# A change to a kernel

A Trainium2 kernel in Tile. Each change is traced through the code before it is run; then its result is given, and at the end why.

## The inputs

From the reference program:

~~~python
kernel_name = 'mk_adaln_ffn_d2_seqx_r4_bd91c2'
~~~

The reference program's inputs, by name, type and shape:

~~~text
x: float32 [128, 64, 1024]
cond_128: float32 [128, 128]
fside_S_0: float32 [64]
L0_cond_W0: float32 [128, 128]
L0_cond_b0: float32 [128]
L0_cond_W1: float32 [128, 128]
L0_cond_b1: float32 [128]
L0_cond_W2: float32 [128, 8]
L0_cond_b2: float32 [8]
L0_cond_weight: float32 [8, 64, 64, 1]
L0_cond_bias_k: float32 [8, 64]
L0_ffn_W_base: float32 [1024, 1024]
L0_ffn_b_base: float32 [1024]
L0_ffn_W_gate: float32 [8, 1024]
L0_ffn_W_thr: float32 [1, 1024]
L0_ffn_b_thr: float32 [1]
L0_ffn_A: float32 [8, 16, 1024]
L0_ffn_B: float32 [8, 1024, 16]
L1_cond_weight: float32 [64, 16, 9]
L1_cond_c_weight: float32 [64, 128]
L1_ffn_gate_w: float32 [8, 1024]
L1_ffn_base_w: float32 [1024, 1024]
L1_ffn_base_b: float32 [1024]
L1_ffn_lora_A: float32 [8, 16, 1024]
L1_ffn_lora_B: float32 [8, 1024, 16]
~~~

## The kernel

This version passes the check below.

~~~python
from contextlib import ExitStack
import concourse.bass as bass
import concourse.tile as tile
from concourse import mybir
from concourse.masks import make_identity
from concourse._compat import with_exitstack
F32 = mybir.dt.float32
FR = mybir.dt.float32r
U32 = mybir.dt.uint32
AF = mybir.ActivationFunctionType
ALU = mybir.AluOpType
AX = mybir.AxisListType
PSUM = bass.MemoryType.PSUM
DRAM = bass.MemoryType.DRAM
P = 128
H = 1024
KC = H // P
KH = KC // 2
NBLK = 64
NSUP = NBLK // 2
E = 8
ER = 128
NG = ER + 10
CUT = {
    "a": (290, ((NG, 0, 152), (0, 152, 442)), 0),
    "b": (292, ((0, 442, 732), (0, 732, H)), 580),
}
NR = 292
NCOL = 2 * 290 + 2 * 292
PIECE = 98
LPIECE = 97
@with_exitstack
def two_layers(
    ctx: ExitStack,
    tc: tile.TileContext,
    x: bass.AP,
    chain: bass.AP,
    rows: bass.AP,
    mixwb: bass.AP,
    w0a: bass.AP,
    w0b: bass.AP,
    bias0: bass.AP,
    lb0: bass.AP,
    toep: bass.AP,
    w1a: bass.AP,
    w1b: bass.AP,
    bias1: bass.AP,
    lb1: bass.AP,
    out: bass.AP,
):
    nc = tc.nc
    const = ctx.enter_context(tc.tile_pool(name="const", bufs=1))
    dram = ctx.enter_context(tc.tile_pool(name="dram", bufs=1, space=DRAM))
    wa_pool = ctx.enter_context(tc.tile_pool(name="wa", bufs=1))
    xin = ctx.enter_context(tc.tile_pool(name="xin", bufs=2))
    half = ctx.enter_context(tc.tile_pool(name="half", bufs=1))
    small = ctx.enter_context(tc.tile_pool(name="small", bufs=2))
    res = ctx.enter_context(tc.tile_pool(name="res", bufs=2))
    ps_m = ctx.enter_context(tc.tile_pool(name="ps_m", bufs=2, space=PSUM))
    ps_c = ctx.enter_context(tc.tile_pool(name="ps_c", bufs=6, space=PSUM))
    def psm(name):
        return ps_m.tile([P, 512], F32, name=name, tag="m")
    def psc(name):
        return ps_c.tile([P, 512], F32, name=name, tag="c")
    start = tc.tile_pool(name="start", bufs=1)
    startup = start.__enter__()
    warm = startup.tile([P, 512], mybir.dt.bfloat16, name="warm")
    nc.vector.memset(warm, 0.0)
    hot = startup.tile([P, 1], F32, name="hot")
    nc.scalar.activation(hot, warm[:, 0:1], AF.Gelu)
    chain_sb = startup.tile([P, 3 * P + E + 64 + 2], F32, name="chain_sb")
    nc.sync.dma_start(out=chain_sb, in_=chain)
    mixwb_sb = startup.tile([P, 64 * 65], F32, name="mixwb_sb")
    nc.gpsimd.memset(mixwb_sb[:, 0 : 32 * 65], 0.0)
    nc.vector.memset(mixwb_sb[:, 32 * 65 :], 0.0)
    for q in range(4):
        nc.sync.dma_start(out=mixwb_sb[0:E, q * 1040 : (q + 1) * 1040], in_=mixwb[:, q * 1040 : (q + 1) * 1040])
    attT = startup.tile([P, P], F32, name="attT")
    nc.vector.memset(attT, 0.0)
    rows_sb = startup.tile([P, E + 64], F32, name="rows_sb")
    nc.scalar.dma_start(out=rows_sb, in_=rows[0 : E + 64].partition_broadcast(P))
    bthr_sb = const.tile([P, 1], F32, name="bthr_sb")
    nc.scalar.dma_start(out=bthr_sb, in_=rows[E + 64 :].partition_broadcast(P))
    cond_sb, cW0_sb, cW1_sb, cW2_sb, cwT_sb, cb0_sb, cb1_sb = (
        chain_sb[:, c0:c1]
        for c0, c1 in (
            (0, P), (P, 2 * P), (2 * P, 3 * P), (3 * P, 3 * P + E), (3 * P + E, 3 * P + E + 64),
            (3 * P + E + 64, 3 * P + E + 65), (3 * P + E + 65, 3 * P + E + 66),
        )
    )
    cb2_sb, fs_sb = rows_sb[:, 0:E], rows_sb[:, E : E + 64]
    mixw_sb, mixb_sb = mixwb_sb[:, 0 : 64 * 64], mixwb_sb[:, 64 * 64 :]
    ident = const.tile([P, P], F32, name="ident")
    make_identity(nc, ident)
    iota = const.tile([P, E], F32, name="iota")
    nc.gpsimd.iota(iota, pattern=[[1, E]], base=0, channel_multiplier=0, allow_small_or_imprecise_dtypes=True)
    diag = const.tile([P, 8, P], F32, name="diag", tag="toep")
    nc.gpsimd.memset(diag[:, 0:4], 0.0)
    nbthr = const.tile([P, 1], F32, name="nbthr")
    nc.vector.tensor_scalar_mul(nbthr, bthr_sb, -1.0)
    def xtile(name, slot):
        return xin.tile([P, 8 * (P + 1)], F32, name=name, tag=f"x{slot}")
    def load_x(i):
        t = xtile(f"x_{i}", i // 2 % 2)
        nc.sync.dma_start(out=t[:, 0:H], in_=x[i])
        return t[:, 0:H]
    def split(t, raw, c):
        nc.scalar.copy(t[:, 0, c], raw)
        nc.vector.tensor_sub(t[:, 1, c], raw, t[:, 0, c].bitcast(F32))
    class Weights:
        SUMS = {5: (0, 1), 6: (3, 5), 7: (3, 0), 4: (2, 6)}
        def __init__(self, src, layer, g):
            self.src, self.layer, self.g = src, layer, g
            self.n = CUT[g][0]
            self.w = {}
            self.raw = {}
        def __getitem__(self, p):
            return self.w[p]
        def alloc(self, pool, ps=range(1, 8)):
            for p in ps:
                self.w[p] = pool.tile(
                    [P, 2, KH, self.n], FR, name=f"w{self.layer}{self.g}{p}", tag=f"w{self.g}{p}"
                )
        def load(self, ks, room, q0=0):
            nq = room.shape[2]
            for i, k in enumerate(ks):
                nc.sync.dma_start(out=room[:, i], in_=self.src[k][:, q0 : q0 + nq])
            for q in range(nq):
                self.raw[(1, 0, 3, 2)[q0 + q], ks] = room[:, :, q]
        def sum(self, p, ks, room=None, eng=nc.gpsimd):
            a, b = self.SUMS[p]
            if room is None:
                room = self.raw[a if p == 4 else b, ks]
            eng.tensor_sub(room, self.raw[a, ks], self.raw[b, ks])
            self.raw[p, ks] = room
        def move(self, p, ks, room):
            nc.scalar.copy(room, self.raw[p, ks])
            self.raw[p, ks] = room
        def split(self, p, ks):
            split(self.w[p], self.raw[p, ks], slice(ks[0], ks[-1] + 1))
    class Lora:
        def __init__(self, src, name):
            self.src, self.name = src, name
        def alloc(self):
            self.t = const.tile([P, 2, NCOL], FR, name=self.name, tag="lora")
        def load(self):
            self.alloc()
            for g in "ab":
                n, _, off = CUT[g]
                for d in range(2):
                    c = slice(off + d * n, off + d * n + n)
                    r = res.tile([P, NR], F32, name=f"{self.name}{off}_{d}", tag="c11", bufs=2)
                    nc.sync.dma_start(out=r[:, 0:n], in_=self.src[:, c])
                    split(self.t, r[:, 0:n], c)
    class Ahead:
        def __init__(self):
            self.room = diag[:, 4:8].rearrange("p k c -> p (k c)")
            self.w = {
                (g, p): dram.tile([P, 2, KH * CUT[g][0]], F32, name=f"wd{g}{p}") for g in "ab" for p in range(1, 8)
            }
            self.lora = dram.tile([P, 2, NCOL], F32, name="lorad")
            self.steps = self.all()
        def slot(self, i, m=PIECE, k=1):
            v = self.room[:, i * PIECE : (i + k) * PIECE]
            return v[:, 0:m] if k == 1 else v.rearrange("p (k c) -> p k c", k=k)[:, :, 0:m]
        def split(self, s, dst, c0, m):
            hi, lo = self.slot(3, m), self.slot(4, m)
            nc.vector.tensor_copy(hi.bitcast(FR), s)
            nc.vector.tensor_sub(lo.bitcast(FR), s, hi)
            nc.sync.dma_start(out=dst[:, :, c0 : c0 + m], in_=self.slot(3, m, 2))
        def all(self):
            for g, src in (("a", w1a), ("b", w1b)):
                width = KH * CUT[g][0]
                for u in range(src.shape[0]):
                    c0 = u * PIECE
                    m = min(PIECE, width - c0)
                    s0, s1, s2 = (self.slot(i, m) for i in range(3))
                    def split(p, s):
                        self.split(s, self.w[g, p], c0, m)
                    nc.sync.dma_start(out=self.slot(0, m, 3), in_=src[u][:, 0:3, 0:m])
                    yield
                    split(1, s0)
                    nc.gpsimd.tensor_sub(s0, s1, s0)
                    yield
                    split(5, s0)
                    nc.gpsimd.tensor_sub(s1, s2, s1)
                    nc.gpsimd.tensor_sub(s0, s2, s0)
                    yield
                    split(3, s2)
                    nc.sync.dma_start(out=s2, in_=src[u][:, 3, 0:m])
                    yield
                    split(7, s1)
                    yield
                    split(6, s0)
                    yield
                    split(2, s2)
                    nc.gpsimd.tensor_sub(s0, s2, s0)
                    yield
                    split(4, s0)
            for u in range(0, NCOL, 3 * LPIECE):
                nc.sync.dma_start(
                    out=self.slot(0, LPIECE, 3), in_=lb1[:, u : u + 3 * LPIECE].rearrange("p (k c) -> p k c", k=3)
                )
                for i in range(3):
                    yield
                    self.split(self.slot(i, LPIECE), self.lora, u + i * LPIECE, LPIECE)
        def step(self):
            next(self.steps, None)
        def fetch(self, W, pool, p):
            W.alloc(pool, (p,))
            nc.gpsimd.dma_start(out=W[p], in_=self.w[W.g, p].rearrange("p h (k c) -> p h k c", k=KH))
        def fetch_lora(self, B):
            B.alloc()
            nc.gpsimd.dma_start(out=B.t, in_=self.lora)
    def bias_row(src, name):
        t = const.tile([P, H], F32, name=name, tag="bias")
        nc.scalar.dma_start(out=t, in_=src.partition_broadcast(P))
        return t
    order = tc.manual_schedule()
    order.__enter__()
    def spin(name, n):
        t = psc(name)
        for _ in range(n):
            nc.tensor.matmul(t, lhsT=warm[:, 0:P], rhs=warm, start=True, stop=True)
    W0a = Weights(w0a, 0, "a")
    W0b = Weights(w0b, 0, "b")
    W1a = Weights(w1a, 1, "a")
    W1b = Weights(w1b, 1, "b")
    W0a.alloc(wa_pool)
    K01, K23 = (0, 1), (2, 3)
    for ks in (K01, K23):
        W0a.load(ks, startup.tile([P, 2, 4, W0a.n], F32, name=f"st0a{ks[0]}"))
    xs = {t: load_x(t) for t in (1, 0)}
    queue = [(p, ks) for p in (1, 2, 3, 6, 7, 5, 4) for ks in (K01, K23)]
    def fill(n):
        for _ in range(min(n, len(queue))):
            W0a.split(*queue.pop(0))
    spin("spin0", 8)
    hid = psm("hid0")
    nc.tensor.matmul(hid[:, 0:P], lhsT=cW0_sb, rhs=cond_sb, start=True, stop=True)
    h1 = startup.tile([P, P], F32, name="h1")
    nc.scalar.activation(h1, hid[:, 0:P], AF.Gelu, bias=cb0_sb)
    spin("spin1", 1)
    hid = psm("hid1")
    nc.tensor.matmul(hid[:, 0:P], lhsT=cW1_sb, rhs=h1, start=True, stop=True)
    h2 = startup.tile([P, P], F32, name="h2")
    nc.scalar.activation(h2, hid[:, 0:P], AF.Gelu, bias=cb1_sb)
    nc.scalar.activation(hot, h2[:, 0:1], AF.Exp)
    spin("spin2", 1)
    lg_ps = psm("lg_ps")
    nc.tensor.matmul(lg_ps[:, 0:E], lhsT=h2, rhs=cW2_sb, start=True, stop=True)
    spin("spin3", 6)
    lg = startup.tile([P, E], F32, name="lg")
    nc.vector.tensor_add(lg, lg_ps[:, 0:E], cb2_sb)
    nmx = startup.tile([P, 1], F32, name="nmx0")
    nc.vector.tensor_reduce(nmx, lg, AX.X, ALU.max, negate=True)
    fill(1)
    att = startup.tile([P, E], F32, name="att")
    asum = startup.tile([P, 1], F32, name="asum")
    nc.scalar.activation(att, lg, AF.Exp, bias=nmx, accum_out=asum)
    arec = startup.tile([P, 1], F32, name="arec")
    nc.vector.reciprocal(arec, asum)
    nc.vector.tensor_scalar_mul(att, att, arec)
    fill(1)
    at_ps = psm("at_ps")
    nc.tensor.transpose(at_ps[0:E, 0:P], att, ident)
    nc.vector.tensor_copy(attT[0:E], at_ps[0:E, 0:P])
    spin("spin4", 2)
    ab_ps = psm("ab_ps")
    nc.tensor.matmul(ab_ps[:, 0:64], lhsT=attT, rhs=mixb_sb, start=True, stop=True)
    ab = startup.tile([P, 64], F32, name="ab")
    nc.vector.tensor_copy(ab, ab_ps[:, 0:64])
    aggb = dram.tile([NBLK, P], F32, name="aggb")
    nc.scalar.dma_start(out=aggb.rearrange("n (b o) -> (n b) o", b=2), in_=ab)
    for ks in (K01, K23):
        W0a.sum(5, ks)
        W0a.sum(6, ks, startup.tile([P, 2, W0a.n], F32, name=f"ts0a{ks[0]}"))
    agg = startup.tile([P, 64, 64], F32, name="agg")
    av = agg.rearrange("b i o -> b (i o)")
    for q in range(8):
        mp = psc(f"mp_{q}")
        nc.tensor.matmul(mp, lhsT=attT, rhs=mixw_sb[:, q * 512 : (q + 1) * 512], start=True, stop=True)
        if q % 2:
            nc.vector.tensor_copy(av[:, q * 512 : (q + 1) * 512], mp)
        else:
            nc.scalar.copy(av[:, q * 512 : (q + 1) * 512], mp)
        if q % 2:
            fill(1)
    cx_ps = psm("cx_ps")
    nc.tensor.matmul(cx_ps[:, 0:64], lhsT=cond_sb, rhs=cwT_sb, start=True, stop=True)
    spin("spin5", 8)
    cx = startup.tile([P, 64], F32, name="cx")
    nc.vector.tensor_add(cx, cx_ps[:, 0:64], fs_sb)
    ctxb = dram.tile([NBLK, P], F32, name="ctxb")
    for t in (1, 0):
        for b in range(2):
            nc.sync.dma_start(
                out=diag[64 * b : 64 * b + 64, t, 64 * b : 64 * b + 64], in_=agg[2 * t + b : 2 * t + b + 1]
            )
    aggd = dram.tile([P, 64, 64], F32, name="aggd")
    nc.sync.dma_start(out=aggd, in_=agg)
    nc.scalar.dma_start(out=ctxb.rearrange("n (b o) -> (n b) o", b=2), in_=cx)
    for p in (7, 4):
        for ks in (K01, K23):
            W0a.sum(p, ks)
    fill(4)
    x1 = [dram.tile([P, KC, P], F32, name=f"x1_{i}", tag=f"x1_{i}") for i in range(NBLK)]
    SLOT = {"A21": "ta", "A22": "tb", "A12": "tb", "S1": "tc", "A11": "td"}
    class Tokens:
        def __init__(self, name):
            self.name = name
            self.op = {}
            self.t = {}
        def new(self, p):
            self.t[p] = half.tile([P, KH, P], F32, name=f"{p}_{self.name}", tag=SLOT[p])
        def load_ab(self, t, pool=None):
            i = 2 * self.j + t
            self.ab[t] = (pool or res).tile([P, P], F32, name=f"ab{t}_{self.name}", tag=f"ab{t if pool else 0}", bufs=1)
            nc.sync.dma_start(out=self.ab[t], in_=self.rows[i].partition_broadcast(P))
        def parts(self, p):
            h = half.tile([P, KH, P], FR, name=f"h{p}_{self.name}", tag="h" + p)
            nc.scalar.copy(h, self.t[p])
            l = half.tile([P, KH, P], FR, name=f"l{p}_{self.name}", tag="l" + p)
            nc.vector.tensor_sub(l, self.t[p], h.bitcast(F32))
            self.op[p] = (h, l)
        def s1(self, eng=nc.gpsimd):
            self.new("S1")
            eng.tensor_add(self.t["S1"], self.t["A21"], self.t["A22"])
        def s2(self):
            self.t["S2"] = t = self.t["A11"]
            nc.vector.tensor_sub(t, self.t["S1"], t)
        def s3(self):
            self.t["S3"] = t = self.t["A21"]
            nc.vector.tensor_sub(t, self.t["A11"], t)
        def s4(self):
            self.t["S4"] = t = self.t["A12"]
            nc.vector.tensor_sub(t, t, self.t["S2"])
        def all(self, fill):
            self.block(0, 0)
            self.parts("A11")
            self.block(1, 0)
            self.block(1, 1)
            self.s1(nc.vector)
            self.parts("A22")
            self.s3()
            self.s2()
            self.parts("S2")
            self.block(0, 1)
            fill(1)
            self.parts("A12")
            fill(1)
            self.s4()
            self.parts("S3")
            fill(1)
            self.parts("S1")
            fill(1)
            self.parts("S4")
            fill(10)
            self.plus(1)
            self.plus(0)
    LEFT = {1: "A11", 2: "A12", 3: "S4", 4: "A22", 5: "S1", 6: "S2", 7: "S3"}
    def prod(p, ps, tok, w, n, first):
        h, l = tok.op[LEFT[p]]
        wt = w[p]
        for k in range(KH):
            for m, (lhs, rhs) in enumerate(((h, 0), (h, 1), (l, 0))):
                nc.tensor.matmul(
                    ps[:, 0:n], lhsT=lhs[:, k], rhs=wt[:, rhs, k],
                    start=first and k == 0 and m == 0, stop=k == KH - 1 and m == 2,
                    skip_group_check=not first,
                )
    class Nothing:
        def __getattr__(self, name):
            return lambda *_: None
    class Pair:
        def __init__(self, src, layer, Wa, Wb, B, gating):
            self.name = src.name
            self.src = src
            self.W, self.B = {"a": Wa, "b": Wb}, B
            self.gating = gating
            self.bank = {}
            self.r = {}
            self.hw = {}
        def prod(self, g, p):
            b = {1: "X", 2: "X", 6: "Y", 7: "Y", 5: "Z", 3: "Z", 4: "V"}[p]
            first = p in (1, 6, 5, 4)
            if first:
                self.bank[g + b] = psc(f"{g}{b}_{self.name}")
            prod(p, self.bank[g + b], self.src, self.W[g], CUT[g][0], first)
        def rtile(self, g, what, bufs=1):
            t = res.tile([P, NR], F32, name=f"{what}_{g}{self.name}", tag=what, bufs=bufs)
            self.r[g + what] = t
            return t[:, 0 : CUT[g][0]]
        def keep(self, g):
            nc.scalar.copy(self.rtile(g, "p1", 2), self.bank[g + "X"][:, 0 : CUT[g][0]])
        def part(self, g, what):
            n = CUT[g][0]
            nc.vector.tensor_add(self.rtile(g, what), self.bank[g + "Y"][:, 0:n], self.r[g + "p1"][:, 0:n])
        def rest(self, g):
            self.add_resid(nc.gpsimd, self.r[g + "r1"], g, 0, 1)
        def both(self, g):
            n = CUT[g][0]
            p1 = self.r[g + "p1"]
            nc.vector.tensor_add(p1[:, 0:n], self.bank[g + "Z"][:, 0:n], p1[:, 0:n])
            self.add_resid(nc.gpsimd, self.r[g + "r2"], g, 1, 0)
            self.add_resid(nc.gpsimd, p1, g, 1, 1)
        def gate(self, t):
            nm = f"{self.name}_{t}"
            hw = small.tile([P, NG], F32, name=f"hw_{nm}", tag="hw", bufs=1)
            if t == 0:
                src = self.bank["aX"]
            else:
                src = hw
                nc.vector.tensor_add(src, self.bank["aV"][:, 0:NG], self.r["ar2"][:, 0:NG])
            w = self.gating(nm, src[:, ER:NG])
            nc.vector.tensor_mul(
                hw[:, 0:ER].rearrange("p (e r) -> p e r", e=E),
                src[:, 0:ER].rearrange("p (e r) -> p e r", e=E),
                w.unsqueeze(2).to_broadcast([P, E, 16]),
            )
            self.hw[t] = hw
        def turn(self, t):
            nm = f"{self.name}_{t}"
            tp = psm(f"tp_{nm}")
            nc.tensor.transpose(tp[:, 0:P], self.hw[t][:, 0:ER], ident)
            hh = small.tile([P, P], FR, name=f"hh_{nm}", tag="hh")
            hl = small.tile([P, P], FR, name=f"hl_{nm}", tag="hl")
            nc.scalar.copy(hh, tp[:, 0:P])
            nc.vector.tensor_sub(hl, tp[:, 0:P], hh.bitcast(F32))
            self.hw[t] = (hh, hl)
        def moe(self, g, b):
            t, d = {"X": (0, 0), "Z": (0, 1), "V": (1, 0), "Y": (1, 1)}[b]
            n, _, off = CUT[g]
            hh, hl = self.hw[t]
            c = slice(off + d * n, off + (d + 1) * n)
            bh, bl = self.B.t[:, 0, c], self.B.t[:, 1, c]
            for m, (lhs, rhs) in enumerate(((hh, bh), (hh, bl), (hl, bh))):
                nc.tensor.matmul(
                    self.bank[g + b][:, 0:n], lhsT=lhs, rhs=rhs, start=False, stop=m == 2,
                    skip_group_check=True,
                )
        def add_resid(self, eng, dst, g, t, d, other=None):
            o, c0, c1 = CUT[g][1][d]
            for v, a0, a1 in self.src.resid(t, c0, c1):
                dd = dst[:, o + a0 - c0 : o + a1 - c0]
                src = dd if other is None else other[:, o + a0 - c0 : o + a1 - c0]
                if len(v.shape) == 3:
                    dd = dd.rearrange("p (u v) -> p u v", u=v.shape[1])
                    src = src.rearrange("p (u v) -> p u v", u=v.shape[1])
                eng.tensor_add(dd, src, v)
        def done(self, g, b):
            t, d = {"X": (0, 0), "Z": (0, 1), "V": (1, 0), "Y": (1, 1)}[b]
            o, c0, c1 = CUT[g][1][d]
            m = o + c1 - c0
            if b == "X":
                self.rtile(g, "c11", 2)
                dst = self.r[g + "c11"]
                self.add_resid(nc.vector, dst, g, 0, 0, self.bank[g + "X"])
            else:
                dst = src = self.r[g + {"Z": "r1", "V": "r2", "Y": "p1"}[b]]
                if g + b == "bZ":
                    self.rtile(g, "c11", 2)
                    dst = self.r[g + "c11"]
                nc.vector.tensor_add(dst[:, o:m], self.bank[g + b][:, o:m], src[:, o:m])
            self.src.store(t, c0, c1, dst[:, o:m])
    def pieces(v, row, c0, c1):
        _, nrow, width = v.shape
        boxes = []
        c = c0
        while c < c1:
            u, a = row(c // width), c % width
            if a or c1 - c < width:
                m = min(width - a, c1 - c)
                boxes.append((v[:, u, a : a + m], c, c + m))
            else:
                k = 1
                while c + (k + 1) * width <= c1 and row(c // width + k) == u + k:
                    k += 1
                m = k * width
                boxes.append((v[:, u : u + k], c, c + m))
            c += m
        return boxes
    def gate0(nm, g):
        mx = small.tile([P, 1], F32, name=f"nm_{nm}", tag="nm")
        nc.vector.tensor_reduce(mx, g[:, 0:E], AX.X, ALU.max, negate=True)
        ex = small.tile([P, E], F32, name=f"ex_{nm}", tag="ex")
        es = small.tile([P, 1], F32, name=f"es_{nm}", tag="es")
        nc.scalar.activation(ex, g[:, 0:E], AF.Exp, bias=mx, accum_out=es)
        th = small.tile([P, 1], F32, name=f"th_{nm}", tag="th")
        nc.scalar.activation(th, g[:, E : E + 1], AF.Exp, bias=nbthr, scale=-1.0)
        nc.vector.tensor_scalar(th, th, 1.0, 8.0, ALU.add, ALU.mult)
        nc.vector.reciprocal(th, th)
        er = small.tile([P, 1], F32, name=f"er_{nm}", tag="er")
        nc.vector.reciprocal(er, es)
        ad = small.tile([P, E], F32, name=f"ad_{nm}", tag="ad")
        nc.vector.tensor_scalar(ad, ex, er, th, ALU.mult, ALU.subtract)
        nc.vector.tensor_scalar_max(ad, ad, 0.0)
        ws = small.tile([P, 1], F32, name=f"ws_{nm}", tag="ws")
        nc.vector.tensor_reduce(ws, ad, AX.X, ALU.add)
        wz = small.tile([P, 1], F32, name=f"wz_{nm}", tag="wz")
        nc.vector.scalar_tensor_tensor(wz, ws, 0.0, ws, ALU.is_equal, ALU.add)
        nc.vector.reciprocal(wz, wz)
        w = small.tile([P, E], F32, name=f"w_{nm}", tag="wt")
        nc.vector.tensor_scalar(w, ad, wz, 2.0, ALU.mult, ALU.mult)
        return w
    class Source0(Tokens):
        def __init__(self, j):
            super().__init__(f"a{j}")
            self.rows = aggb
            self.j = j
            self.x = {}
            self.ab = {}
        def loads(self, after=None):
            for t in (1, 0):
                i = 2 * self.j + t
                self.x[t] = load_x(i)
            self.mixing()
        def mixing(self):
            for t in (1, 0):
                i = 2 * self.j + t
                if self.j == 0:
                    self.load_ab(t, startup)
                    continue
                dg = diag[:, 2 * (self.j % 2) + t, :]
                for b in range(2):
                    nc.sync.dma_start(out=dg[64 * b : 64 * b + 64, 64 * b : 64 * b + 64], in_=aggd[2 * i + b])
        def block(self, t, n):
            p = (("A11", "A12"), ("A21", "A22"))[t][n]
            self.new(p)
            m = psm(f"mx_{self.name}_{t}_{n}")
            xt = self.x[t]
            dg = diag[:, 2 * (self.j % 2) + t, :]
            for q in range(KH):
                k = KH * n + q
                nc.tensor.matmul(
                    m[:, q * P : (q + 1) * P], lhsT=xt[:, k * P : (k + 1) * P], rhs=dg, start=True, stop=True
                )
            nc.vector.tensor_add(
                self.t[p],
                m.rearrange("p (k c) -> p k c", k=KH),
                self.ab[t].unsqueeze(1).to_broadcast([P, KH, P]),
            )
        def plus(self, t):
            nc.gpsimd.tensor_add(self.x[t], self.x[t], bias0_sb)
        def resid(self, t, c0, c1):
            return pieces(self.x[t].rearrange("p (t s) -> p s t", s=8), lambda u: (u + 4) % 8, c0, c1)
        def store(self, t, c0, c1, src):
            o = x1[2 * self.j + t].rearrange("p s t -> p (s t)")
            nc.sync.dma_start(out=o[:, c0:c1], in_=src)
        def residual(self):
            pass
        def residual_plus(self):
            pass
    def gate1(nm, g):
        mx = small.tile([P, E], F32, name=f"mx_{nm}", tag="ex")
        nc.vector.max(mx, g[:, 0:E])
        ix = small.tile([P, E], U32, name=f"ix_{nm}", tag="ix")
        nc.vector.max_index(ix, mx, g[:, 0:E])
        df = small.tile([P, 1], F32, name=f"df_{nm}", tag="nm")
        nc.vector.tensor_sub(df, mx[:, 1:2], mx[:, 0:1])
        w2 = small.tile([P, 1], F32, name=f"w2_{nm}", tag="es")
        nc.scalar.activation(w2, df, AF.Exp)
        w1_ = small.tile([P, 1], F32, name=f"w1_{nm}", tag="th")
        nc.vector.tensor_scalar(w1_, w2, 1.0, 0.5, ALU.add, ALU.mult)
        nc.vector.reciprocal(w1_, w1_)
        nc.vector.tensor_mul(w2, w2, w1_)
        o1 = small.tile([P, E], F32, name=f"o1_{nm}", tag="ad")
        nc.vector.scalar_tensor_tensor(
            o1, iota, ix[:, 0:1], w1_.to_broadcast([P, E]), ALU.is_equal, ALU.mult
        )
        o2 = small.tile([P, E], F32, name=f"o2_{nm}", tag="ad2")
        nc.vector.scalar_tensor_tensor(
            o2, iota, ix[:, 1:2], w2.to_broadcast([P, E]), ALU.is_equal, ALU.mult
        )
        w = small.tile([P, E], F32, name=f"w_{nm}", tag="wt")
        nc.vector.tensor_add(w, o1, o2)
        return w
    class Source1(Tokens):
        def __init__(self, j):
            super().__init__(f"b{j}")
            self.rows = ctxb
            self.j = j
            self.x = {}
            self.ab = {}
            self.r = {}
        def loads(self):
            for t in (1, 0):
                i = 2 * self.j + t
                xf = xtile(f"xc_{i}", 0)
                xc = xf.rearrange("p (s t) -> p s t", s=8)
                nc.gpsimd.memset(xc[0:64, :, 0:1], 0.0)
                nc.gpsimd.memset(xc[64:128, :, P : P + 1], 0.0)
                v = x1[i].rearrange("(g c) s t -> s c g t", c=16)
                for s in range(8):
                    o = 1 if s < 4 else 0
                    nc.sync.dma_start(out=xc[16 * s : 16 * s + 16, :, o : o + P], in_=v[s])
                self.x[t] = xc
        def plus(self, t):
            pass
        def residual(self):
            for t in (0, 1):
                i = 2 * self.j + t
                r = xtile(f"xr_{i}", 1)
                rv = r[:, 0:H].rearrange("p (s t) -> p s t", s=8)
                nc.sync.dma_start(out=rv[:, 4:8], in_=x1[i][:, 0:4])
                nc.sync.dma_start(out=rv[:, 0:4], in_=x1[i][:, 4:8])
                self.r[t] = r[:, 0:H]
        def residual_plus(self):
            for t in (0, 1):
                nc.gpsimd.tensor_add(self.r[t], self.r[t], bias1_sb)
        def block(self, t, n):
            lo_, hi_ = (("A11", "A12"), ("A21", "A22"))[t]
            if n == 0:
                self.new(lo_)
                self.new(hi_)
            m = psm(f"cv_{self.name}_{t}_{n}")
            xc = self.x[t]
            for g in range(4):
                for j in range(2):
                    nc.tensor.matmul(
                        m[:, g * P : (g + 1) * P],
                        lhsT=xc[:, 4 * n + g, j : j + P],
                        rhs=toep_sb[:, g, j, :],
                        start=j == 0,
                        stop=j == 1,
                    )
            mv = m.rearrange("p (g q o) -> p g q o", g=4, q=8)
            bv = self.ab[t][:, 64 * n : 64 * n + 64].rearrange("p (g o) -> p g o", g=4).unsqueeze(2)
            for q0, p in ((0, lo_), (KH, hi_)):
                nc.vector.tensor_add(
                    self.t[p][:, :, 64 * n : 64 * n + 64].rearrange("p q (g o) -> p g q o", g=4),
                    mv[:, :, q0 : q0 + KH],
                    bv.to_broadcast([P, 4, KH, 16]),
                )
        def resid(self, t, c0, c1):
            return pieces(self.r[t].rearrange("p (s t) -> p t s", s=8), lambda u: u, c0, c1)
        def store(self, t, c0, c1, src):
            nc.sync.dma_start(out=out[2 * self.j + t][:, c0:c1], in_=src)
    def run_pair(pr, nxt, steps=None, late=False):
        steps = steps or {}
        def at(place):
            for f in steps.get(place, ()):
                f()
        def loads():
            nxt.loads()
            nxt.load_ab(1)
        pr.src.residual()
        at("a0")
        if not late:
            loads()
        pr.prod("a", 1)
        pr.keep("a")
        at("a1")
        pr.prod("a", 6)
        pr.part("a", "r1")
        at("a6")
        pr.prod("a", 2)
        pr.gate(0)
        pr.src.residual_plus()
        at("a2")
        pr.prod("a", 7)
        pr.part("a", "r2")
        pr.rest("a")
        at("a7")
        pr.prod("a", 5)
        pr.both("a")
        at("a5")
        pr.prod("a", 4)
        pr.turn(0)
        pr.gate(1)
        at("a4")
        pr.prod("a", 3)
        at("a3")
        if late:
            loads()
        for b in "XZ":
            pr.moe("a", b)
            pr.done("a", b)
        pr.prod("b", 4)
        nxt.block(1, 0)
        nxt.block(1, 1)
        nxt.load_ab(0)
        pr.turn(1)
        at("b4")
        pr.prod("b", 1)
        pr.keep("b")
        nxt.s1()
        nxt.parts("A22")
        for b in "VY":
            pr.moe("a", b)
            pr.done("a", b)
        at("b1")
        pr.prod("b", 6)
        pr.part("b", "r1")
        pr.rest("b")
        nxt.block(0, 0)
        nxt.block(0, 1)
        nxt.plus(1)
        at("b6")
        pr.prod("b", 2)
        nxt.parts("A11")
        nxt.s3()
        nxt.s2()
        at("b2")
        pr.prod("b", 7)
        pr.part("b", "r2")
        nxt.parts("S2")
        at("b7")
        pr.prod("b", 5)
        pr.both("b")
        nxt.plus(0)
        nxt.parts("A12")
        for b in "XV":
            pr.moe("b", b)
            pr.done("b", b)
        nxt.s4()
        at("b5")
        pr.prod("b", 3)
        nxt.parts("S3")
        for b in "YZ":
            pr.moe("b", b)
            pr.done("b", b)
        nxt.parts("S1")
        nxt.parts("S4")
        at("b3")
    src = Source0(0)
    src.x = xs
    src.mixing()
    bias0_sb = bias_row(bias0, "bias0_sb")
    src.all(fill)
    B0 = Lora(lb0, "lora0")
    B0.load()
    start.__exit__(None, None, None)
    wb_pool = ctx.enter_context(tc.tile_pool(name="wb", bufs=1))
    K0, K1, K2, K3 = ((k,) for k in range(KH))
    class Second:
        def __init__(self, W, slot):
            self.W, self.slot = W, slot
        def spare(self, t):
            r = half.tile([P, KH * P], F32, name=f"st{self.W.layer}{t}{len(self.W.raw)}", tag=t)
            return r[:, 0 : self.W.n].unsqueeze(1)
        def load0(self):
            W = self.W
            for ks in (K0, K1):
                t = xtile(f"st{W.layer}{ks[0]}", self.slot)
                W.load(ks, t[:, 0 : 3 * W.n].rearrange("p (k q c) -> p k q c", k=1, q=3))
        def load1(self):
            W = self.W
            self.own = wb_pool.tile([P, 2, 4, W.n], F32, name=f"st{W.layer}w", tag="wb5")
            W.load(K23, self.own[:, :, 0:2])
            W.load(K23, self.own[:, :, 2:3], 3)
            for ks, t, q in ((K0, "tc", 3), (K1, "td", 3), (K2, "ta", 2), (K3, "tb", 2)):
                W.load(ks, self.spare(t).unsqueeze(1), q)
        def sums0(self):
            W = self.W
            for i, ks in enumerate((K0, K1)):
                W.sum(5, ks, self.own[:, i, 3:4])
                t = res.tile([P, NR], F32, name=f"ws{W.layer}{i}", tag="c11", bufs=2)
                W.sum(6, ks, t[:, 0 : W.n].unsqueeze(1))
                W.sum(7, ks)
        def raws0(self):
            W = self.W
            for p in (2, 1, 3):
                for ks in (K0, K1):
                    W.split(p, ks)
            for ks in (K0, K1):
                W.sum(4, ks, eng=nc.vector)
        def rest0(self):
            W = self.W
            for p in (6, 7, 4):
                for ks in (K0, K1):
                    W.split(p, ks)
            for ks, t in ((K0, "tc"), (K1, "td")):
                W.move(5, ks, self.spare(t))
        def raws1(self):
            W = self.W
            W.split(1, K23)
            W.sum(5, K23)
            W.split(2, K23)
            for i, ks in enumerate((K2, K3)):
                W.split(3, ks)
                for p in (0, 1, 2, 5):
                    W.raw[p, ks] = W.raw[p, K23][:, i : i + 1]
                t = res.tile([P, NR], F32, name=f"ws{W.layer}{i + 2}", tag="c11", bufs=2)
                W.sum(6, ks, t[:, 0 : W.n].unsqueeze(1))
                W.sum(4, ks)
                W.sum(7, ks)
        def rest1(self):
            W = self.W
            for ks, t in ((K2, "ta"), (K3, "tb")):
                W.move(5, ks, self.spare(t))
            for p in (6, 4, 7):
                for ks in (K2, K3):
                    W.split(p, ks)
            W.alloc(wb_pool, (5,))
            for ks in (K0, K1, K2, K3):
                W.split(5, ks)
    two0 = Second(W0b, 1)
    two0.load0()
    steps0 = {
        "a0": [lambda: W0b.alloc(wb_pool, (1, 2, 3, 4, 6, 7)), two0.load1, two0.sums0],
        "a1": [two0.raws0],
        "a6": [two0.rest0],
        "a2": [two0.raws1],
        "a7": [two0.rest1],
    }
    B1 = Lora(lb1, "lora1")
    ahead = Ahead()
    def fetch(W, pool, *ps):
        return [lambda p=p: ahead.fetch(W, pool, p) for p in ps]
    steps_mid = {k: [ahead.step] for k in ("a6", "a2", "a5", "b4", "b6", "b7", "b3")}
    steps_last = {
        "a6": fetch(W1a, wa_pool, 1),
        "a2": fetch(W1a, wa_pool, 6),
        "a7": fetch(W1a, wa_pool, 2),
        "a5": fetch(W1a, wa_pool, 7),
        "a4": fetch(W1a, wa_pool, 5),
        "a3": fetch(W1a, wa_pool, 4),
        "b4": fetch(W1a, wa_pool, 3),
        "b6": fetch(W1b, wb_pool, 4),
        "b2": fetch(W1b, wb_pool, 1),
        "b7": fetch(W1b, wb_pool, 6),
        "b5": fetch(W1b, wb_pool, 2),
        "b3": fetch(W1b, wb_pool, 7),
    }
    for j in range(NSUP):
        last_ = j == NSUP - 1
        if last_:
            toep_sb = const.tile([P, 4, 2, P], F32, name="toep_sb", tag="toep")
            nc.sync.dma_start(out=toep_sb, in_=toep)
        nxt = Source1(0) if last_ else Source0(j + 1)
        run_pair(
            Pair(src, 0, W0a, W0b, B0, gate0), nxt, steps_last if last_ else steps_mid if j else steps0, j == 0
        )
        src = nxt
    bias1_sb = bias_row(bias1, "bias1_sb")
    steps1 = {
        "a1": fetch(W1b, wb_pool, 5, 3),
        "a6": [lambda: ahead.fetch_lora(B1)],
    }
    for j in range(NSUP):
        nxt = Source1(j + 1) if j + 1 < NSUP else Nothing()
        run_pair(Pair(src, 1, W1a, W1b, B1, gate1), nxt, None if j else steps1)
        src = nxt
    order.__exit__(None, None, None)
def _layout(a):
    import numpy as np
    f = {k: np.asarray(v) for k, v in a.items()}
    perm = np.arange(H).reshape(P, 8)[:, [4, 5, 6, 7, 0, 1, 2, 3]].T.reshape(-1)
    major = np.arange(H).reshape(P, 8).T.reshape(-1)
    def weights(base, low, gates, order, rows):
        bt = base.T[:, order]
        head = np.zeros((H, NG), np.float32)
        head[:, 0:ER] = low.reshape(ER, H).T
        n = ER
        for g in gates:
            head[:, n : n + g.shape[0]] = g.T
            n += g.shape[0]
        res = []
        for g in "ab":
            n, halves, _ = CUT[g]
            q = np.zeros((2, 2, P, KH, n), np.float32)
            for d, (o, c0, c1) in enumerate(halves):
                w = np.zeros((H, n), np.float32)
                if o:
                    w[:, 0:o] = head
                w[:, o : o + c1 - c0] = bt[:, c0:c1]
                q[:, d] = rows(w)
            res.append(q.reshape(4, P, KH, n)[[0, 1, 3, 2]].transpose(2, 1, 0, 3))
        return res
    def cut(q):
        t = q.transpose(1, 2, 0, 3).reshape(P, 4, -1)
        t = np.pad(t, ((0, 0), (0, 0), (0, -t.shape[2] % PIECE)))
        return t.reshape(P, 4, -1, PIECE).transpose(2, 0, 1, 3)
    def lora(b, order):
        bt = b.transpose(0, 2, 1).reshape(ER, H)[:, order]
        res = np.zeros((ER, NCOL), np.float32)
        for n, halves, off in CUT.values():
            for d, (o, c0, c1) in enumerate(halves):
                res[:, off + d * n + o : off + d * n + o + c1 - c0] = bt[:, c0:c1]
        return res
    w0 = weights(
        f["L0_ffn_W_base"], f["L0_ffn_A"], [f["L0_ffn_W_gate"], f["L0_ffn_W_thr"]], perm,
        lambda w: w.reshape(2, KH, P, -1).transpose(0, 2, 1, 3),
    )
    ident = np.arange(H)
    w1 = weights(
        f["L1_ffn_base_w"], f["L1_ffn_lora_A"], [f["L1_ffn_gate_w"]], ident,
        lambda w: w.reshape(P, 2, KH, -1).transpose(1, 0, 2, 3),
    )
    mw = f["L0_cond_weight"][..., 0]
    cw = f["L1_cond_weight"].reshape(4, 16, 16, 9)
    toep = np.zeros((8, 16, 4, 2, 8, 16), np.float32)
    for s in range(8):
        for j in range(2):
            for p in range(8):
                k = 8 * j + s - p
                if 0 <= k <= 8:
                    toep[s, :, :, j, p, :] = cw[:, :, :, k].transpose(2, 0, 1)
    d = {
        "x": f["x"].reshape(NBLK, P, H),
        "chain": np.concatenate(
            [
                f["cond_128"].T, f["L0_cond_W0"], f["L0_cond_W1"], f["L0_cond_W2"], f["L1_cond_c_weight"].T,
                f["L0_cond_b0"].reshape(P, 1), f["L0_cond_b1"].reshape(P, 1),
            ],
            axis=1,
        ),
        "rows": np.concatenate([f["L0_cond_b2"], f["fside_S_0"], f["L0_ffn_b_thr"]]),
        "mixwb": np.concatenate([mw.transpose(0, 2, 1).reshape(E, 64 * 64), f["L0_cond_bias_k"]], axis=1),
        "w0a": w0[0],
        "w0b": w0[1],
        "bias0": f["L0_ffn_b_base"],
        "lb0": lora(f["L0_ffn_B"], perm),
        "toep": toep.reshape(P, 4, 2, P),
        "w1a": cut(w1[0]),
        "w1b": cut(w1[1]),
        "bias1": f["L1_ffn_base_b"][major],
        "lb1": lora(f["L1_ffn_lora_B"], ident),
    }
    return {k: np.ascontiguousarray(v) for k, v in d.items()}
def kernel(**inputs):
    import concourse.bacc as bacc
    from concourse.bass_utils import run_bass_kernel_spmd as run
    nc = bacc.Bacc("TRN2", target_bir_lowering=False, num_devices=1)
    arrays, args = {}, []
    for name, a in _layout(inputs).items():
        arrays[f"in_{name}"] = a
        args.append(nc.dram_tensor(f"in_{name}", a.shape, mybir.dt.from_np(a.dtype), kind="ExternalInput").ap())
    args.append(nc.dram_tensor("out_0", (NBLK, P, H), F32, kind="ExternalOutput").ap())
    with tile.TileContext(nc) as tc:
        two_layers(tc, *args)
    r = run(nc, [arrays], core_ids=[0])
    return r.results[0]["out_0"].reshape(P, 64, H)
~~~

## The check

Each version is built for the chip and then run in the instruction-level simulator with its race detector on. The run must end, and the outputs must be finite and agree with the reference within bounds. A version can fail by a data race, a semaphore race, a deadlock, NaN or inf, wrong values, a read of memory that it has not written, or a refusal by the build. The simulator fills memory that was never written with NaN and refuses most reads of bytes that still belong to an earlier tile. Tile gives a tile its slot at its first write; tiles of one tag take their slots in the order in which the code first writes them, while other ready work may be reordered; a deadlock over slots is found when the kernel is built. The race detector takes semaphore waits and drains, with what follows from them, as order. Queue order serves between TensorE's matmuls and transposes, except in the row-tile case below; on another engine it does not order a compute instruction's write after an earlier compute instruction's read, whatever the distance. It also counts as data races, when nothing orders them, two engines on one PSUM bank and 32-partition quadrant, reads included; two matmuls from different row tiles of one tiling mode into one bank and quadrant; and two Pool instructions in which different Q7 cores both read or both write the same 16 partitions, the cores being counted from each operand's start partition. A wait on an engine's compute instruction covers its earlier compute instructions. Most reads of SBUF or PSUM bytes last written under another tensor's name are refused, padding included.

## Change 1, to the kernel above

~~~diff
--- before.py
+++ after.py
@@ -27,8 +27,7 @@
 }
 NR = 292
 NCOL = 2 * 290 + 2 * 292
-PIECE = 98
-LPIECE = 97
+PIECE = 73
 @with_exitstack
 def two_layers(
     ctx: ExitStack,
@@ -159,53 +158,80 @@
                 (g, p): dram.tile([P, 2, KH * CUT[g][0]], F32, name=f"wd{g}{p}") for g in "ab" for p in range(1, 8)
             }
             self.lora = dram.tile([P, 2, NCOL], F32, name="lorad")
+            self.queue = []
+            self.pair = 3
             self.steps = self.all()
-        def slot(self, i, m=PIECE, k=1):
+        def slot(self, i, k=1):
             v = self.room[:, i * PIECE : (i + k) * PIECE]
-            return v[:, 0:m] if k == 1 else v.rearrange("p (k c) -> p k c", k=k)[:, :, 0:m]
+            return v if k == 1 else v.rearrange("p (k c) -> p k c", k=k)
+        def later(self, out, in_):
+            self.queue.append((out, in_))
         def split(self, s, dst, c0, m):
-            hi, lo = self.slot(3, m), self.slot(4, m)
+            i = self.pair
+            self.pair = 8 - i
+            hi, lo = self.slot(i)[:, 0:m], self.slot(i + 1)[:, 0:m]
             nc.vector.tensor_copy(hi.bitcast(FR), s)
             nc.vector.tensor_sub(lo.bitcast(FR), s, hi)
-            nc.sync.dma_start(out=dst[:, :, c0 : c0 + m], in_=self.slot(3, m, 2))
+            self.later(dst[:, :, c0 : c0 + m], self.slot(i, 2)[:, :, 0:m])
         def all(self):
-            for g, src in (("a", w1a), ("b", w1b)):
-                width = KH * CUT[g][0]
-                for u in range(src.shape[0]):
-                    c0 = u * PIECE
-                    m = min(PIECE, width - c0)
-                    s0, s1, s2 = (self.slot(i, m) for i in range(3))
-                    def split(p, s):
-                        self.split(s, self.w[g, p], c0, m)
-                    nc.sync.dma_start(out=self.slot(0, m, 3), in_=src[u][:, 0:3, 0:m])
-                    yield
-                    split(1, s0)
-                    nc.gpsimd.tensor_sub(s0, s1, s0)
-                    yield
-                    split(5, s0)
-                    nc.gpsimd.tensor_sub(s1, s2, s1)
-                    nc.gpsimd.tensor_sub(s0, s2, s0)
-                    yield
-                    split(3, s2)
-                    nc.sync.dma_start(out=s2, in_=src[u][:, 3, 0:m])
-                    yield
-                    split(7, s1)
-                    yield
-                    split(6, s0)
-                    yield
-                    split(2, s2)
-                    nc.gpsimd.tensor_sub(s0, s2, s0)
-                    yield
-                    split(4, s0)
-            for u in range(0, NCOL, 3 * LPIECE):
-                nc.sync.dma_start(
-                    out=self.slot(0, LPIECE, 3), in_=lb1[:, u : u + 3 * LPIECE].rearrange("p (k c) -> p k c", k=3)
-                )
-                for i in range(3):
-                    yield
-                    self.split(self.slot(i, LPIECE), self.lora, u + i * LPIECE, LPIECE)
+            s0, s1, s2 = 0, 1, 2
+            units = [(g, src[u], u * PIECE) for g, src in (("a", w1a), ("b", w1b)) for u in range(src.shape[0])]
+            def load(i, u, q):
+                if u < len(units):
+                    self.later(self.slot(i), units[u][1][:, q])
+            load(s0, 0, 0)
+            load(s1, 0, 1)
+            load(s2, 0, 2)
+            yield
+            for u, (g, _, c0) in enumerate(units):
+                m = min(PIECE, KH * CUT[g][0] - c0)
+                a, b, c = (self.slot(i)[:, 0:m] for i in (s0, s1, s2))
+                def split(p, s):
+                    self.split(s, self.w[g, p], c0, m)
+                split(1, a)
+                nc.gpsimd.tensor_sub(a, b, a)
+                yield
+                split(5, a)
+                nc.gpsimd.tensor_sub(b, c, b)
+                nc.gpsimd.tensor_sub(a, c, a)
+                yield
+                split(3, c)
+                load(s2, u, 3)
+                yield
+                split(7, b)
+                load(s1, u + 1, 0)
+                yield
+                split(6, a)
+                yield
+                split(2, c)
+                nc.gpsimd.tensor_sub(a, c, a)
+                load(s2, u + 1, 1)
+                yield
+                split(4, a)
+                load(s0, u + 1, 2)
+                yield
+                s0, s1, s2 = s1, s2, s0
+            cuts = list(range(0, NCOL, PIECE))
+            def load_lora(j):
+                if j < len(cuts):
+                    m = min(PIECE, NCOL - cuts[j])
+                    self.later(self.slot(j % 3)[:, 0:m], lb1[:, cuts[j] : cuts[j] + m])
+            for j in range(3):
+                load_lora(j)
+            yield
+            for j, c0 in enumerate(cuts):
+                m = min(PIECE, NCOL - c0)
+                self.split(self.slot(j % 3)[:, 0:m], self.lora, c0, m)
+                load_lora(j + 3)
+                yield
         def step(self):
-            next(self.steps, None)
+            for out_, in_ in self.queue:
+                nc.scalar.dma_start(out=out_, in_=in_)
+            self.queue = []
+            return next(self.steps, self)
+        def end(self):
+            while self.queue or self.step() is not self:
+                self.step()
         def fetch(self, W, pool, p):
             W.alloc(pool, (p,))
             nc.gpsimd.dma_start(out=W[p], in_=self.w[W.g, p].rearrange("p h (k c) -> p h k c", k=KH))
@@ -808,20 +834,19 @@
     ahead = Ahead()
     def fetch(W, pool, *ps):
         return [lambda p=p: ahead.fetch(W, pool, p) for p in ps]
-    steps_mid = {k: [ahead.step] for k in ("a6", "a2", "a5", "b4", "b6", "b7", "b3")}
+    steps_mid = {k: [ahead.step] for k in ("a6", "a2", "a5", "a3", "b4", "b6", "b7", "b3")}
+    steps_end = {**steps_mid, "b3": [ahead.step, ahead.end]}
     steps_last = {
         "a6": fetch(W1a, wa_pool, 1),
-        "a2": fetch(W1a, wa_pool, 6),
-        "a7": fetch(W1a, wa_pool, 2),
-        "a5": fetch(W1a, wa_pool, 7),
-        "a4": fetch(W1a, wa_pool, 5),
-        "a3": fetch(W1a, wa_pool, 4),
-        "b4": fetch(W1a, wa_pool, 3),
-        "b6": fetch(W1b, wb_pool, 4),
-        "b2": fetch(W1b, wb_pool, 1),
-        "b7": fetch(W1b, wb_pool, 6),
-        "b5": fetch(W1b, wb_pool, 2),
-        "b3": fetch(W1b, wb_pool, 7),
+        "a7": fetch(W1a, wa_pool, 6),
+        "a5": fetch(W1a, wa_pool, 2),
+        "a3": fetch(W1a, wa_pool, 7),
+        "b4": fetch(W1a, wa_pool, 5),
+        "b1": fetch(W1a, wa_pool, 4),
+        "b6": fetch(W1a, wa_pool, 3),
+        "b2": fetch(W1b, wb_pool, 4),
+        "b5": fetch(W1b, wb_pool, 1),
+        "b3": fetch(W1b, wb_pool, 6),
     }
     for j in range(NSUP):
         last_ = j == NSUP - 1
@@ -830,13 +855,16 @@
             nc.sync.dma_start(out=toep_sb, in_=toep)
         nxt = Source1(0) if last_ else Source0(j + 1)
         run_pair(
-            Pair(src, 0, W0a, W0b, B0, gate0), nxt, steps_last if last_ else steps_mid if j else steps0, j == 0
+            Pair(src, 0, W0a, W0b, B0, gate0), nxt, steps_last if last_ else steps0 if not j else steps_end if j == NSUP - 2 else steps_mid, j == 0
         )
         src = nxt
     bias1_sb = bias_row(bias1, "bias1_sb")
     steps1 = {
-        "a1": fetch(W1b, wb_pool, 5, 3),
-        "a6": [lambda: ahead.fetch_lora(B1)],
+        "a0": [lambda: ahead.fetch_lora(B1)],
+        "a1": fetch(W1b, wb_pool, 2),
+        "a2": fetch(W1b, wb_pool, 7),
+        "a5": fetch(W1b, wb_pool, 5),
+        "a3": fetch(W1b, wb_pool, 3),
     }
     for j in range(NSUP):
         nxt = Source1(j + 1) if j + 1 < NSUP else Nothing()
~~~

### Trace

1. The hunks in order.
   - `PIECE` goes from 98 to 73 and `LPIECE` goes away. This changes `cut` on the host and the slots in `room`.
   - `Ahead.__init__` gains `queue` and `pair = 3`.
   - `slot` loses its width argument, and `later` collects DMA operands.
   - `split` alternates between slots 3,4 and 5,6 of `diag[:, 4:8]`.
   - `all` is rewritten with rotating slots 0 to 2, one load per quadrant, and a LoRA loop over 73-column cuts.
   - `step` issues the queued DMAs on `nc.scalar`, then advances the generator. `end` drains it.
   - `steps_mid` gains "a3" and `steps_end` is new. `steps_last` and `steps1` move the fetches (tags `wa1..7`, `wb1..7`, `lora`).
   - The `run_pair` call picks among four step tables.

2. Bounds of the room. `diag[:, 4:8]` gives 4*128 = 512 columns. The highest slot is 6, which ends at 7*73 = 511. `slot(5, 2)` covers 365..511 and rearranges as 2 by 73. `self.pair = 8 - i` gives 3, 5, 3, 5. The mixing blocks use index `2 * (j % 2) + t`, at most 3, so the room stays apart from them. Every view starts on a 4-byte element, which is what the Trainium skill's SBUF page asks of an fp32 operand (operand start alignment).

3. Shapes from the host. For group a the width is 4*290 = 1160, padded to 1168 = 16*73. For b it is 4*292 = 1168, so no padding. `units` has 32 entries. `units[u][1][:, q]` is [128, 73] and the slot is [128, 73]. In the last a unit c0 = 1095 and m = 65, so the destination ends at 1160 exactly. For b unit 15, m = 73 and the end is 1168. LoRA: `NCOL` = 1164, 16 cuts, last c0 = 1095, m = 69, end 1164. Every DRAM column later fetched is written, and `LPIECE` has no remaining use.

4. Does the deferred load arrive in program order before its reader? First unit: step 1 queues q0, q1, q2 into slots 0, 1, 2. Step 2 issues those three before `split(1, a)`. The a2 to b3 sequence then runs: step 2 splits B11 and makes a = B12-B11. Step 3 splits that, makes b = B22-B12 and a = B22-B12+B11. Step 4 splits B22 and queues q3 into slot 2. Step 5 issues that load first, then splits b and queues the next q0 into slot 1. Step 6 issues it; b has no reader left. `split(6, a)` follows. Step 7 reads c as B21, makes a = B21-a, and queues the next q1 into slot 2. Step 8 issues that after both reads of c, splits product 4, and queues the next q2 into slot 0. Step 9 issues it after `split(4, a)`. The products match the old ones, 1, 5, 3, 7, 6, 2, 4.

5. Rotation. After unit 0, (s0, s1, s2) = (1, 2, 0), which hold q0, q1, q2 of unit 1. Unit 1 puts q0 of unit 2 in slot 2, q1 in slot 0 and q2 in slot 1, and the rotation gives (2, 0, 1). In unit 16, the first of group b, `units` supplies `w1b` and `g` is "b", with the load already issued from unit 15's steps. In unit 31 `u < len(units)` stops the three loads for unit 32, while q3 of unit 31 still loads. The inner `split` is called within its own iteration, so its captured `g`, `c0`, `m` are current.

6. Can the store read a pair already overwritten? Each step has exactly one split. Split n fills pair i and queues the store; step n+1 issues the store before filling the other pair; step n+2 refills pair i. The refill therefore follows the store in program order, and Tile adds a wait on its completion because it tracks write-after-read. The store reads only `[:, :, 0:m]`, the columns just written. The two halves of the destination match hi and lo.

7. LoRA phase. The step after unit 31 issues the store of product 4 and queues cuts 0, 1, 2 into slots 0, 1, 2, whose last readers are earlier. The next step issues them, splits cut 0, and queues cut 3 into slot 0, issued a step later. A middle trip, j = 7: slot 1, filled by the load queued at j = 4. The last, j = 15: slot 0, filled by the one queued at j = 12, with m = 69 in both load and split.

8. Does everything finish? Yields: 1 + 32*7 + 1 + 16 = 242, and a 243rd step issues the last store. Pairs j = 1..30 make 8 steps each, 240. At j = 30 "b3" runs the 240th step and then `end`. The queue is non-empty, so steps 241, 242 and 243 run; step 243 empties the queue and its return value is dropped. The test then calls `step`, which gets `self` from the exhausted generator, and the loop ends. Nothing remains unissued.

9. Tag "toep". `toep_sb` reuses the slot of `diag` at j = 31. The last accesses of `diag` are the blocks of `Source0(31)` and `end`, both inside pair 30. No deferred DMA touches `diag` afterwards, so the slot can be released.

10. Fetches against the last readers. In pair 31, W1a 1 comes at "a6", 6 at "a7", 2 at "a5", 7 at "a3", 5 at "b4", 4 at "b1", 3 at "b6". Each comes after `pr.prod("a", p)` with the same p. W1b 4 at "b2" follows b4's product, 1 at "b5" follows b1's, 6 at "b3" follows b6's. In layer 1 pair 0: 2 at "a1", 7 at "a2", 5 at "a5", 3 at "a3", all before `pr.prod("b", 4)`. All fourteen are present once, and `at` exists for each key. `fetch_lora` at "a0" follows the last `moe("b", ...)` of layer 0 and precedes `moe("a", "X")` of layer 1.

11. The ACT queue as issuer. These are plain fp32 copies SBUF to DRAM and DRAM to SBUF with no cast, legal on HWDGE by the Trainium skill's DMA page; the casting fetch stays on Pool. Could ACT block in a cycle? For its data each queued DMA waits only on DVE, Pool or DMA work issued earlier in the code, and the slots it needs are already held by `diag`. With `manual_schedule` keeping each engine's order, no data or slot wait of theirs is on a later instruction. DRAM reads in `fetch` name the same tiles as the stores, so they wait on the DMA completion, not on queue position.

12. Weighing. Slots, columns, rotation, drain count and fetch order all agree, and no read precedes its write. The riskiest new access is the deferred load into a slot just split, such as `load(s2, u, 3)`; it is closed by `step` issuing the queue before `next(self.steps, self)`. The other is the tail of the LoRA stores, closed by the `while self.queue` loop in `end`. The forecast is a pass, with a small remainder for builder behaviour.

Verdict before the run: it passes the check (chance of passing: 90 in 100).

### Result

The version passed the check.

## Why change 1 passed

A near version produced NaN or inf:

~~~text
NonfiniteError: lorad_442 has 55040 nan elements, 18.470790378006875%
~~~

From that version to this one:

~~~diff
--- before.py
+++ after.py
@@ -229,5 +229,8 @@
                 nc.scalar.dma_start(out=out_, in_=in_)
             self.queue = []
-            self.left = next(self.steps, None)
+            return next(self.steps, self)
+        def end(self):
+            while self.queue or self.step() is not self:
+                self.step()
         def fetch(self, W, pool, p):
             W.alloc(pool, (p,))
@@ -833,4 +836,5 @@
         return [lambda p=p: ahead.fetch(W, pool, p) for p in ps]
     steps_mid = {k: [ahead.step] for k in ("a6", "a2", "a5", "a3", "b4", "b6", "b7", "b3")}
+    steps_end = {**steps_mid, "b3": [ahead.step, ahead.end]}
     steps_last = {
         "a6": fetch(W1a, wa_pool, 1),
@@ -852,5 +856,5 @@
         nxt = Source1(0) if last_ else Source0(j + 1)
         run_pair(
-            Pair(src, 0, W0a, W0b, B0, gate0), nxt, steps_last if last_ else steps_mid if j else steps0, j == 0
+            Pair(src, 0, W0a, W0b, B0, gate0), nxt, steps_last if last_ else steps0 if not j else steps_end if j == NSUP - 2 else steps_mid, j == 0
         )
         src = nxt
~~~

The easiest place to break is the tail of the deferred work. `all` now yields 1 + 32*7 + 1 + 16 = 242 times, and a store queued in one step is issued only at the start of the next, so 243 calls of `step` are needed. Pairs 1 to 30 give 30*8 = 240, and `steps_last` has none.

In the near version, call 227 + j splits LoRA cut j. Call 240 splits cut 13 and queues its store, which never goes out; cuts 14 and 15 are never split. Missing columns: 73 + 73 + 69 = 215. Over 128 partitions and two halves that is 55040, and 55040 of 128*2*1164 = 297984 is 18.47 %, exactly the message about `lorad`. `fetch_lora` reads the whole tile, so it meets memory never written, which the check fills with NaN.

Here `"b3": [ahead.step, ahead.end]` in pair 30 runs `while self.queue or self.step() is not self`. Calls 241 to 243 split cuts 14 and 15 and issue the last stores. The next call gets `self` from `return next(self.steps, self)` and stops the loop with an empty queue. The deciding rule is in the code, that every queued store needs one more `step`; the NaN fill comes from the check.

On a chip. No chip run of this version is shown, and a pass in the simulator leaves that open.

The trace in hindsight. The forecast was right. Step 8 decided it: 242 yields, 240 regular calls and the drain through call 243 all recount correctly, and the near version's 215 missing columns agree with them. Step 6 is false where it says "Each step has exactly one split": call 1, call 226 (which issues the store of product 4 and queues three LoRA loads), call 243 and the call after it have none. The alternation still holds, because `self.pair` changes per split and every call issues the queue first. The pass settles, for the simulator, step 11's doubts about the ACT queue and the DRAM dependencies, and step 10's fetch order. No step rested on left-out lines.

To carry over. When a change defers DMAs by one step of a generator driven by a fixed schedule, count the yields plus the final issuing call against the calls made, and check that the remainder is drained before the result is read.
